# A change to a kernel

A Trainium2 kernel in raw Bass. Each change is traced through the code before it is run; then its result is given, and at the end why.

## The inputs

From the reference program:

~~~python
kernel_name = 'mk_xattn_ffn_d1_seqx_r4_89c59a'
~~~

The reference program's inputs, by name, type and shape:

~~~text
x: float32 [8, 256, 512]
ctx_2048: float32 [8, 256, 512]
mask_SxS2_bc0: bool [256, 256]
mask_BxS2_bk0: bool [8, 256]
L0_xattn_Wq: float32 [512, 512]
L0_xattn_bq: float32 [512]
L0_xattn_Wk: float32 [128, 512]
L0_xattn_bk: float32 [128]
L0_xattn_Wv: float32 [128, 512]
L0_xattn_bv: float32 [128]
L0_xattn_Wo: float32 [512, 512]
L0_xattn_bo: float32 [512]
L0_ffn_w1: float32 [2048, 512]
L0_ffn_b1: float32 [2048]
L0_ffn_ln_g: float32 [2048]
L0_ffn_ln_b: float32 [2048]
L0_ffn_w2: float32 [512, 2048]
L0_ffn_b2: float32 [512]
~~~

## The kernel

This version passes the check below. Parts that the changes do not touch are left out, as marked.

~~~python
from contextlib import ExitStack
import concourse.bass as bass
from concourse import mybir
ALU = mybir.AluOpType
ACT = mybir.ActivationFunctionType
AX = mybir.AxisListType
F32 = mybir.dt.float32
BF16 = mybir.dt.bfloat16
U8 = mybir.dt.uint8
I32 = mybir.dt.int32
I16 = mybir.dt.int16
P = 128
B, T, D = 8, 256, 512
TT = T // P
H, G, HD = 32, 8, 16
R = H // G
KD = D // P
INNER = 2048
KI = INNER // P
NC = INNER // 512
TERMS = [(0, 2), (0, 1), (0, 0), (1, 0), (2, 0), (1, 1)]
Q_TERMS = [slice(0, 3), slice(3, 6, 2), slice(4, 5)]
K_TERMS = [slice(2, 5), slice(1, 6, 4), slice(0, 1)]
ROWS_SPLIT = len(TERMS) * HD
ROW_MASK = ROWS_SPLIT
# ... lines 26 to 31 left out
QMIN = 1e-5
PT_SLOTS = 4
ROW_LOADS = 3
# ... lines 35 to 40 left out
def wait_for(eng, sem, value):
    if value > 0:
        eng.wait_ge(sem, value)
def build(nc, x, ctxT, mask_q, mask_k, mask_row0, pad, wq, wkv, wo, bq, bk, bv, bo,
          w1, b1, ln_g, ln_b, w2, b2, out):
    with ExitStack() as ctx:
# ... lines 47 to 52 left out
        wq_sb = sb("wq_sb", [P, KD, D])
        wkv_sb = sb("wkv_sb", [P, KD, 2 * P])
        wo_sb = sb("wo_sb", [P, R, D])
        w1t = sb("w1t", [P, KD, INNER], BF16)
        w2t = sb("w2t", [P, KI, D], BF16)
        bq_sb = sb("bq_sb", [P, R])
        bk_sb = sb("bk_sb", [P, 1])
        bv_sb = sb("bv_sb", [P, 4])
# ... lines 61 to 67 left out
        ones = sb("ones", [P, P])
# ... lines 69 to 74 left out
        wscale = sb("wscale", [P, 2])
# ... lines 76 to 80 left out
        ctx_sb = sb("ctx_sb", [P, KD, T])
        xnT = sb("xnT", [P, KD, T])
        rest = sb("rest", [P, R + 1, T])
        part = sb("part", [P, 3, R + 1, T], BF16)
        Q = sb("Q", [P, G, R, T], BF16)
        K = sb("K", [P, G, T], BF16)
# ... lines 87 to 128 left out
        mq_u8 = masks_u8[:, 0:2 * T].rearrange("p (t n) -> p t n", t=TT)
        mk_u8 = masks_u8[:, 2 * T:4 * T].rearrange("p (t n) -> p t n", t=TT)
        m0_u8 = masks_u8[:, 4 * T:5 * T]
        pad_u8 = masks_u8[0:B, 5 * T:6 * T]
        dcol = sb("dcol", [P, 1])
        wsum_c = sb("wsum_c", [P, 2, 4])
        wsum = sb("wsum", [P, 2])
# ... lines 136 to 139 left out
        bv_cols = x1[:, 0, 0, :].rearrange("p (j m) -> p j m", j=4)
        b1_in = o_raw[:, 0:16]
# ... lines 142 to 150 left out
        turned_back = ctx_sb[:].rearrange("p k t -> p (k t)")
        S0 = ps("S0", [P, R, T])
        S1 = ps("S1", [P, R, T])
        PV = ps("PV", [P, R, T])
        ST = [S0, S1]
        RING_1 = [S0, S1, PV]
        FF = ps("FF", [P, 2, 512])
# ... lines 158 to 163 stand in the diff
        last_rec = sb("last_rec", [P, 2, 16])
        q_d = nc.dram_tensor("q_d", (B, ROWS_SPLIT, G, R * T), BF16, kind="Internal").ap()
        k_d = nc.dram_tensor("k_d", (B, ROWS_SPLIT, G, T), BF16, kind="Internal").ap()
        m_d = nc.dram_tensor("m_d", (3, H * T), BF16, kind="Internal").ap()
        neg_d = nc.dram_tensor("neg_d", (B, G * T), BF16, kind="Internal").ap()
        b1_d = nc.dram_tensor("b1_d", (3, INNER), BF16, kind="Internal").ap()
        rec_d = nc.dram_tensor("rec_d", (PIECES, R, 512), F32, kind="Internal").ap()
        names = """w_kv w_q w_bias w_masks w_one w_bo w_two w_b1 c_ident c_table c_ones c_identb c_row c_vones c_const
        c_zero k_dif k_dcol k_flagp k_flag k_flag2 k_neg k_negd k_mneg k_flagi k_b1 k_b1d k_b1r k_bv k_bvp k_bo
# ... lines 173 to 179 stand in the diff
        xq_a xqT_ps inv_ps xqT_made inv_made f1_ps silu_made gelu_made mu_made sqd_made
        e_1 e_3 g_made y_made sq_made hmax_made
        l_1 l_2 l_4 l_5 l_7 l_8 d_1 d_2 d_4 d_5 d_7 d_8 hs_made hqT_ps hqT_made f2_ps
# ... lines 183 to 188 stand in the diff
                return b if 0 <= b < B else None
            for n in range(-1, B + 2):
# ... lines 191 to 210 stand in the diff
            weight_chunk(w1, 0)
            weight_chunk(w1, 1)
            def load_x(a):
                wait_for(sp, S["xnT_ps"], a)
                sp.dma_start(x_sb[:], x[a]).then_inc(S["x_in"], 16)
            def load_context(a):
                wait_for(sp, S["kv_ps"], a)
                sp.dma_start(ctx_sb[:], ctxT[a]).then_inc(S["ctx_in"], 16)
# ... lines 219 to 221 left out
            def part_out(a, n, into, terms, source, width, landed):
                rows = into[a].rearrange("(m d) g n -> m (d g) n", d=HD)[terms]
                m = rows.shape[0]
                sp.dma_start(rows.rearrange("m p n -> p m n"),
                             source.unsqueeze(1).broadcast_to([P, m, width])).then_inc(S[landed], 16)
            def query_parts(a):
                for n, (made, count) in enumerate((("q_made", 4), ("q2_made", 1), ("q3_made", 1))):
                    sp.wait_ge(S[made], count * (a + 1))
                    part_out(a, n, q_d, Q_TERMS[n], part[:, n, 0:R, :].rearrange("p r t -> p (r t)"), R * T, "q_out")
            def key_parts(a):
                for n, made in enumerate(("k_made", "k2_made", "k3_made")):
                    sp.wait_ge(S[made], a + 1)
                    part_out(a, n, k_d, K_TERMS[n], part[:, n, R, :], T, "k_out")
            def rows_back(a, half):
                if half == 0:
                    sp.wait_ge(S["q_out"], 48 * a + 48)
                    sp.wait_ge(S["k_out"], 48 * a + 48)
                wait_for(sp, S["s2_ps"], 16 * a - 8 + 8 * half)
                gs = slice(4 * half, 4 * half + 4)
                landed = S[f"rows_in{half}"]
                sp.dma_start(Q[0:ROWS_SPLIT, gs, :, :].rearrange("d g r t -> d (g r t)"),
                             q_d[a][:, gs, :].rearrange("d g n -> d (g n)")).then_inc(landed, 16)
                sp.dma_start(K[0:ROWS_SPLIT, gs, :].rearrange("d g t -> d (g t)"),
# ... lines 245 to 250 stand in the diff
                sp.wait_ge(S["m_out"], 16 * c + 16)
                sp.dma_start(Q[ROW_MAX:ROW_MAX + 3, :, :, :].rearrange("p g r t -> p (g r t)"),
                             m_d).then_inc(S["m_in"], 16)
            def denominators(c, piece):
                sp.wait_ge(S["o_made"], PIECES * c + piece + 1)
                cols = slice(512 * (piece % 2), 512 * (piece % 2) + 512)
# ... lines 257 to 262 left out
            def reciprocals(c):
# ... lines 264 to 267 left out
                for piece in range(PIECES):
                    rows, gs = 64 * (piece // 2), 2 * (piece % 2)
                    sp.dma_start(rec[rows:rows + 64, gs:gs + 2, :].rearrange("p g t -> p (g t)"),
                                 rec_d[piece].unsqueeze(0).broadcast_to([HD, R, 512])).then_inc(S["rec_in"], 16)
            def reciprocals_last(c):
# ... lines 273 to 277 left out
                for piece in range(2):
                    sp.dma_start(rec[first_half, 2 * piece:2 * piece + 2, :].rearrange("p g t -> p (g t)"),
                                 rec_d[piece].unsqueeze(0).broadcast_to([HD, R, 512])).then_inc(S["rec_in"], 16)
# ... lines 281 to 286 left out
            def store(t):
                if t < B - 1:
                    sp.wait_ge(S["out_made"], 2 * t + 2)
                    sp.dma_start(out[t], x1_of(t)).then_inc(S["out_stored"], 16)
                else:
                    for tok in range(TT):
                        sp.wait_ge(S["out_made"], 2 * t + tok + 1)
                        sp.dma_start(out[t][:, tok, :], x1_of(t)[:, tok, :]).then_inc(S["out_stored"], 16)
            def negatives():
                sp.wait_ge(S["k_neg"], 1)
                sp.dma_start(neg_d.rearrange("b (g t) -> b g t", g=G), negk).then_inc(S["k_negd"], 16)
# ... lines 298 to 305 stand in the diff
                sp.dma_start(b1_d.rearrange("c (p n) -> p c n", p=P), b1_part).then_inc(S["k_b1d"], 16)
                sp.wait_ge(S["k_b1d"], 16)
                sp.wait_ge(S["c_zero"], 2)
                for n, cb in enumerate(B1_PARTS):
                    sp.dma_start(b1_rows[n:n + 1, :], b1_d[cb:cb + 1, :]).then_inc(S["k_b1r"], 16)
            def second_weights():
# ... lines 312 to 314 left out
                for to, of in ((b2_bc, b2), (g_bc, ln_g), (b_bc, ln_b)):
                    sp.dma_start(to[:], of.partition_broadcast(P)).then_inc(S["w_two"], 16)
            def body(c, a, f, t):
                if c == B - 1:
# ... lines 319 to 324 left out
                    numerators_last(0)
# ... lines 326 to 345 stand in the diff
                    rows_back(a, 0)
                if c is not None:
# ... lines 348 to 350 left out
                    denominators(c, 3)
# ... lines 352 to 359 stand in the diff
                    second_weights()
# ... lines 361 to 365 left out
        def _(pool):
# ... lines 367 to 377 left out
            pool.memset(Q[96:ROWS_2, :, :, :].rearrange("p g r t -> p (g r t)").bitcast(F32), ONES_PAIR
                        ).then_inc(S["c_row"], 1)
# ... lines 380 to 385 left out
            def norm_1(a):
                pool.wait_ge(S["ln1_ve"], a + 1)
                tt(rs1[:, :, 1], rs1[:, :, 0], cst("-1/2"), ALU.pow, "ln1_rs")
            def norm_1_apply(a):
                pool.wait_ge(S["ln1_rs"], a + 1)
                for t in range(TT):
                    pool.tensor_scalar(x_sb[:, t, :], x_sb[:, t, :], mv1[:, t, 0:1], rs1[:, t, 1:2],
                                       ALU.subtract, ALU.mult).then_inc(S["xn_made"], 1)
            def divide(c):
                pool.wait_ge(S["rec_in"], 16 * PIECES * (c + 1))
                pool.wait_ge(S["num_in"], 128 * c + 128)
                tt(num[:], num[:], rec[:], ALU.mult, "on_made")
# ... lines 398 to 401 left out
            def residual(c):
                if at_start(c):
                    pool.wait_ge(S["k_bo"], 1)
                pool.wait_ge(S["xr_in"], 16 * c + 16)
                tt(xb_sb[:], xb_sb[:], bo_bc[:].unsqueeze(1).broadcast_to([P, TT, D]), ALU.add, "xb_made")
# ... lines 407 to 427 left out
            def scale_2(t):
                pool.wait_ge(S["d_1"], t + 1)
# ... lines 430 to 446 stand in the diff
                    scale_2(t)
                    residual_2(f)
                    residual(c)
# ... lines 450 to 469 left out
                if f is not None:
# ... lines 471 to 482 stand in the diff
                    mean_3(f, 0)
# ... lines 484 to 486 left out
        def _(pe):
            def mask_flag():
                pe.wait_ge(S["c_ones"], 1)
# ... lines 490 to 534 stand in the diff
            def project_kv(a):
# ... lines 536 to 555 stand in the diff
                if n < 2:
                    wait_for(pe, S["pt_made"], 16 * (a - 1) + 15 + n)
                elif n == 2:
                    wait_for(pe, S["o_made"], PIECES * a)
                else:
                    pe.wait_ge(S["max_made"], 16 * a + n - 2)
                to = RING_1[n % 3]
                for r in range(R):
# ... lines 564 to 567 left out
                    last = pe.matmul(to[:, r, :], Q[0:ROWS_1, g, r, t * P:(t + 1) * P],
                                     K[0:ROWS_1, g, :], start=not masked, stop=True)
                last.then_inc(S["s1_ps"], 1)
            def turn_max(c):
                pe.wait_ge(S["m_f"], c + 1)
                for t in range(TT):
                    last = pe.transpose(
                        S0[:, 0, 0:T // 2].bitcast(BF16)[0:3 * H, t * P:(t + 1) * P],
                        mpart[:, t, :, :].rearrange("p c h -> p (c h)"), identb[:])
                last.then_inc(S["mT_ps"], 1)
            def scores_2(c, n, masked):
# ... lines 579 to 583 left out
                for pair in range(2):
# ... lines 585 to 588 left out
                    last = pe.matmul(where, K[0:ROWS_2, g, kt * P:(kt + 1) * P],
                                     Q[0:ROWS_2, g, 2 * pair:2 * pair + 2, :], start=not masked, stop=True)
                last.then_inc(S["s2_ps"], 1)
            def values(c, n):
                g, kt = n // TT, n % TT
                pe.wait_ge(S["pt_made"], 16 * c + n + 1)
                if n == 0:
                    pe.wait_ge(S["v_placed"], c + 1)
                    wait_for(pe, S["x1_made"], 2 * c)
                if n in (8, 12):
                    pe.wait_ge(S["o_made"], PIECES * c + n // 4 - 1)
                for r in range(R):
                    last = pe.matmul(PV[32 * r:32 * r + 32, g % 4, :], vaug[:, c % 2, kt, g, :],
                                     PT[:, n % PT_SLOTS, r, :], start=(kt == 0), stop=(kt == TT - 1),
                                     skip_group_check=True)
                last.then_inc(S["pv_made"], 1)
            def project_out(f, t, c):
                if at_start(f):
                    pe.wait_ge(S["w_one"], 16)
                if t == 0 and f < B - 1:
                    pe.wait_ge(S["on_made"], f + 1)
                    pe.wait_ge(S["o_made"], PIECES * (f + 1))
                    pe.wait_ge(S["max_made"], 16 * c + 15)
# ... lines 612 to 615 left out
                for g in range(R):
                    last = pe.matmul(PVw[:, 512 * t:512 * (t + 1)], num[:, g, t * P:(t + 1) * P],
                                     wo_sb[:, g, :], start=(g == 0), stop=(g == R - 1))
                last.then_inc(S["wo_ps"], 1)
            def turn_xq(f, a):
# ... lines 621 to 631 left out
                for k in range(KD):
                    for t in range(TT):
                        last = pe.transpose(
# ... lines 635 to 638 left out
                for t in range(TT):
                    last = pe.transpose(FF[:, 1, 0:T // 2].bitcast(BF16)[:, t * P:(t + 1) * P],
# ... lines 641 to 676 left out
            def turn_hq(t, n, f):
# ... lines 678 to 684 left out
                for k in range(8):
                    last = pe.transpose(FF[:, n % 2, :].bitcast(BF16)[:, k * P:(k + 1) * P],
                                        h_low[:, tok, (8 * half + k) * P:(8 * half + k + 1) * P], identb[:])
                last.then_inc(S["hqT_ps"], 1)
            def turn_hq_last(t, n):
# ... lines 690 to 693 left out
                for k in range(8):
                    last = pe.transpose(S1w[:, 512 * half:512 * half + 512].bitcast(BF16)[:, k * P:(k + 1) * P],
                                        source[:, tok, (8 * half + k) * P:(8 * half + k + 1) * P], identb[:])
                last.then_inc(S["hqT_ps"], 1)
            def layer_2_last(t, tok):
                pe.wait_ge(S["hqT_made"], 4 * t + (2 * tok + 2 if t == B - 1 else 4))
                if t > B - 3:
                    pe.wait_ge(S["out_made"], 2 * t + tok - 1)
                for k in range(KI):
                    last = pe.matmul(S0w[:, 512 * tok:512 * tok + 512], hqT[:, k, tok * P:(tok + 1) * P], w2t[:, k, :],
                                     start=(k == 0), stop=(k == KI - 1))
                last.then_inc(S["f2_ps"], 1)
            def layer_2(t, n, f):
                tok, quarter = n // 4, n % 4
                if at_start(t) and n == 0:
                    pe.wait_ge(S["w2_done"], 1)
                if quarter == 0:
                    pe.wait_ge(S["hqT_made"], 4 * t + 4)
                    pe.wait_ge(S["silu_made"], 8 * f + 7 + tok)
                for k in range(quarter * KI // 4, (quarter + 1) * KI // 4):
                    last = pe.matmul(FF[:, tok, :], hqT[:, k, tok * P:(tok + 1) * P], w2t[:, k, :],
                                     start=(k == 0), stop=(k == KI - 1))
# ... lines 716 to 737 stand in the diff
                        scores_2(c, 2 * g + 1, masked)
# ... lines 739 to 748 left out
                    turn_hq(t, 3, f)
# ... lines 750 to 755 stand in the diff
                        layer_2(t, n - 8, f)
            def last_body_of(c, f, t, masked):
                if c is not None:
# ... lines 759 to 761 left out
                    for g in range(G + 1):
                        if g < G:
# ... lines 764 to 800 left out
            def batches(masked):
# ... lines 802 to 844 stand in the diff
                wait_for(act, S["pv_made"], 16 * c + n - PT_SLOTS + 1)
                act.activation(PT[:, n % PT_SLOTS, :, :], ST[n % 2][:], ACT.Exp, scale=0.25
                               ).then_inc(S["pt_made"], 1)
            def values_out(c, piece):
                act.wait_ge(S["pv_made"], 16 * c + 4 * piece + 4)
                if at_start(c):
# ... lines 851 to 854 left out
                if c == 2:
# ... lines 856 to 863 stand in the diff
                                   ).then_inc(S["w_abs"], 1)
            def silu(f, n):
                t, c = n // NC, n % NC
                act.wait_ge(S["f1_ps"], 8 * f + n + 1)
                if n == 0:
                    act.wait_ge(S["b_4"], f + 1)
                    if at_start(f):
# ... lines 871 to 873 left out
                act.activation(h_of(f)[:, t, c * 512:(c + 1) * 512], FF[:, n % 2, :], ACT.Silu,
                               scale=s2[:, 7, t:t + 1]).then_inc(S["silu_made"], 1)
            def gelu(f, t):
                act.wait_ge(S["silu_made"], 8 * f + 4 * t + 4)
# ... lines 878 to 931 left out
            def body(c, a, f, t):
# ... lines 933 to 953 stand in the diff
                        if n in (5, 9, 13):
                            values_out(c, (n - 5) // 4)
                    values_out(c, 3)
                if at_start(c):
                    weight_abs_sum(1)
# ... lines 959 to 967 left out
        def _(dve):
            dve.memset(table_call[:], 0.0).then_inc(S["c_table"], 1)
            dve.memset(ones[:], 1.0).then_inc(S["c_ones"], 1)
            def masks():
                dve.wait_ge(S["w_masks"], 64)
# ... lines 973 to 989 left out
            def key_masks():
                dve.wait_ge(S["k_flagp"], 1)
                dve.tensor_scalar(flag_f[:, 0:1], PV[:, 0, 0:1], 0.5, None, ALU.is_gt).then_inc(S["k_flag"], 1)
# ... lines 993 to 996 left out
                dve.scalar_tensor_tensor(out=negf, in0=m0_u8[0:B, :], scalar=flag_f[0:B, 1:2], in1=pad_u8,
                                         op0=ALU.mult, op1=ALU.add).then_inc(S["k_flag2"], 1)
                dve.wait_ge(S["k_flag2"], 1)
                dve.tensor_scalar(negk, negf.unsqueeze(1).broadcast_to([B, G, T]), -BIG, None, ALU.mult
                                  ).then_inc(S["k_neg"], 1)
                dve.tensor_copy(flag_i[:], flag_f[:, 0:1]).then_inc(S["k_flagi"], 1)
            def weight_total(n):
                dve.wait_ge(S["w_abs"], 4 * n + 4)
# ... lines 1005 to 1011 stand in the diff
                                  ).then_inc(S["w_z"], 1)
                dve.reciprocal(winv[:, n:n + 1], wscale[:, n:n + 1]).then_inc(S["w_inv"], 1)
# ... lines 1014 to 1021 left out
            def output_bias():
                dve.wait_ge(S["w_bo"], 16)
                dve.wait_ge(S["k_bvp"], 1)
                dve.tensor_tensor(bo_bc[:], FF[:, 0, :], bo_bc[:], ALU.add).then_inc(S["k_bo"], 1)
            def carry():
                dve.memset(carrier[:], 0.0).then_inc(S["carried"], 1)
            def norm_1(a):
                dve.wait_ge(S["x_in"], 16 * a + 16)
                for t in range(TT):
                    dve.bn_stats(ln1[:, t, :], x_sb[:, t, :]).then_inc(S["ln1_st"], 1)
                dve.wait_ge(S["ln1_st"], 2 * a + 2)
                carry()
                for t in range(TT):
# ... lines 1035 to 1042 stand in the diff
            def query_rests(a):
# ... lines 1044 to 1050 stand in the diff
                wait_for(dve, S["q_out"], 48 * a)
                dve.tensor_scalar(part[:, 1, 0:R, :], rest[:, 0:R, :], 1.0, None, ALU.mult
                                  ).then_inc(S["q2_made"], 1)
                dve.wait_ge(S["q2_made"], a + 1)
                dve.tensor_tensor(part[:, 2, 0:R, :], rest[:, 0:R, :], part[:, 1, 0:R, :], ALU.subtract
# ... lines 1056 to 1062 stand in the diff
                wait_for(dve, S["k_out"], 48 * a)
                dve.tensor_scalar(part[:, 1, R, :], rest[:, R, :], 1.0, None, ALU.mult).then_inc(S["k2_made"], 1)
                dve.wait_ge(S["k2_made"], a + 1)
                dve.tensor_tensor(part[:, 2, R, :], rest[:, R, :], part[:, 1, R, :], ALU.subtract
                                  ).then_inc(S["k3_made"], 1)
            def maximum(a, n):
                g, t = n // TT, n % TT
                dve.wait_ge(S["s1_ps"], 16 * a + n + 1)
                dve.tensor_reduce(negm[:, t, R * g:R * g + R], RING_1[n % 3][:], AX.X, ALU.max, negate=True
                                  ).then_inc(S["max_made"], 1)
            def maximum_parts(c):
                dve.wait_ge(S["max_made"], 16 * c + 16)
# ... lines 1075 to 1345 left out
            def body(c, a, f, t):
# ... lines 1347 to 1352 left out
                if t == B - 1:
# ... lines 1354 to 1368 stand in the diff
                    shift(t, 0)
                if f is not None:
                    residual_1(f, 0)
# ... lines 1372 to 1379 stand in the diff
                    residual_1(f, 1)
                    norm_2(f)
# ... lines 1382 to 1393 stand in the diff
                    weight_scale(1)
# ... lines 1395 to 1403 left out
                if t is not None:
# ... lines 1405 to 1412 stand in the diff
                for n in range(16):
                    if t is not None and n == 15:
                        residual_2(t, 1)
                    if a is not None:
                        maximum(a, n)
                    if t is not None and n == 11:
# ... lines 1419 to 1424 stand in the diff
def _layouts(x, ctx_2048, mask_SxS2_bc0, mask_BxS2_bk0, L0_xattn_Wq, L0_xattn_bq, L0_xattn_Wk,
# ... lines 1426 to 1429 left out
    wk = np.asarray(L0_xattn_Wk).reshape(G, HD, D).transpose(1, 0, 2).reshape(P, D)
# ... lines 1431 to 1469 left out
~~~

## The check

Each version is built for the chip and then run in the instruction-level simulator with its race detector on. The run must end, and the outputs must be finite and agree with the reference within bounds. A version can fail by a data race, a semaphore race, a deadlock, NaN or inf, wrong values, a read of memory that it has not written, or a refusal by the build. The simulator fills memory that was never written with NaN and refuses most reads of bytes that still belong to an earlier tile. The race detector takes semaphore waits and drains, with what follows from them, as order. Queue order serves between TensorE's matmuls and transposes, except in the row-tile case below; on another engine it does not order a compute instruction's write after an earlier compute instruction's read, whatever the distance. It also counts as data races, when nothing orders them, two engines on one PSUM bank and 32-partition quadrant, reads included; two matmuls from different row tiles of one tiling mode into one bank and quadrant; and two Pool instructions in which different Q7 cores both read or both write the same 16 partitions, the cores being counted from each operand's start partition. A wait on an engine's compute instruction covers its earlier compute instructions. Most reads of SBUF or PSUM bytes last written under another tensor's name are refused, padding included.

## Change 1, to the kernel above

~~~diff
--- before.py
+++ after.py
@@ -158,6 +158,12 @@
         PVw = PV[:, :, :].rearrange("p r t -> p (r t)")
         FFw = FF[:, :, :].rearrange("p r t -> p (r t)")
         FFr = FFw.rearrange("p (r t) -> p r t", r=R)
+        def front_of(w):
+            return S0[:, :, :] if w == 1 else FFr
+        def front_flat(w):
+            return S0[:, :, :].rearrange("p r t -> p (r t)") if w == 1 else FFw
+        def pair_of(a):
+            return S1[:, :, :].rearrange("p r t -> p (r t)") if a < 2 else FFw
         S0w = S0[:, :, :].rearrange("p r t -> p (r t)")
         S1w = S1[:, :, :].rearrange("p r t -> p (r t)")
         first_half = slice(0, 64)
@@ -173,7 +179,7 @@
         w_chunk0 w_chunk1 w_chunk2 w_chunk3 w_z carried w_abs w_sum w_tot w_mean w_inv w_step w1_done w2_done
         x_in ctx_in xr_in xb_made ln1_st ln1_mv ln1_ve ln1_rs xn_made xnT_ps xnT_made
         kv_ps k_made v_placed q_ps q_made r1q_made q2_made q3_made r1k_made k2_made k3_made
-        q_out k_out rows_in0 rows_in1
+        q_out k_out rows_first rows_in0 rows_in1
         s1_ps max_made m_a m_b m_c m_d1 m_e m_f mT_ps mT_made m_out m_in
         s2_ps pt_made pv_made o_made num_in den_in denr rec_out rec_in on_made wo_ps x1_made
         ln2_st ln2_mv x1b_made a_1 a_2 hn_made amax_made b_1 b_2 b_3 b_4 b_5 b_6 b_7 b_8 b_9
@@ -183,6 +189,8 @@
         out_made out_stored
         v_turned v_rec v_scaled v_back num_last""".split()
         S = {n: sem(n) for n in names}
+        def weight_sum_ps(n):
+            return PV[:, 0, 0:1] if n == 0 else FF[:, 1, 1:2]
         block = ctx.enter_context(nc.Block())
         def over_batches(body):
             def valid(b):
@@ -191,20 +199,14 @@
                 body(valid(n), valid(n + 1), valid(n - 1), valid(n - 2))
         def at_start(b):
             return b == 0
+        def next_front(a):
+            return a + 1 if a is not None and a + 1 < B else None
         @block.sync
         def _(sp):
             sp.dma_start(x_sb[:], x[0]).then_inc(S["x_in"], 16)
-            sp.dma_start(wq_sb[:], wq).then_inc(S["w_q"], 16)
             sp.dma_start(ctx_sb[:], ctxT[0]).then_inc(S["ctx_in"], 16)
             sp.dma_start(wkv_sb[:], wkv).then_inc(S["w_kv"], 16)
-            sp.dma_start(bq_sb[:], bq).then_inc(S["w_bias"], 16)
-            sp.dma_start(bk_sb[:], bk).then_inc(S["w_bias"], 16)
-            sp.dma_start(bv_sb[:], bv).then_inc(S["w_bias"], 16)
-            sp.dma_start(mq_u8, mask_q).then_inc(S["w_masks"], 16)
-            sp.dma_start(mk_u8, mask_k).then_inc(S["w_masks"], 16)
-            sp.dma_start(m0_u8, mask_row0.partition_broadcast(P)).then_inc(S["w_masks"], 16)
-            sp.dma_start(pad_u8, pad).then_inc(S["w_masks"], 16)
-            sp.dma_start(b1_in, b1.rearrange("o (p n) -> (o p) n", p=P)).then_inc(S["w_b1"], 16)
+            sp.dma_start(wq_sb[:], wq).then_inc(S["w_q"], 16)
             def weight_chunk(w, n):
                 cols = slice(2048 * n, 2048 * n + 2048)
                 sp.dma_start(work[:, cols], w[:, cols]).then_inc(S[f"w_chunk{n}"], 16)
@@ -245,6 +247,16 @@
                              k_d[a][:, gs, :].rearrange("d g n -> d (g n)")).then_inc(landed, 16)
                 sp.dma_start(K[ROW_MASK:ROW_MASK + 1, gs, :].rearrange("p g t -> p (g t)"),
                              neg_d[a:a + 1, 4 * T * half:4 * T * half + 4 * T]).then_inc(landed, 16)
+            def rows_back_first():
+                sp.wait_ge(S["q_out"], 48)
+                sp.wait_ge(S["k_out"], 48)
+                for gs, landed in ((slice(0, 2), "rows_first"), (slice(2, 4), "rows_in0"), (slice(4, 8), "rows_in1")):
+                    sp.dma_start(Q[0:ROWS_SPLIT, gs, :, :].rearrange("d g r t -> d (g r t)"),
+                                 q_d[0][:, gs, :].rearrange("d g n -> d (g n)")).then_inc(S[landed], 16)
+                    sp.dma_start(K[0:ROWS_SPLIT, gs, :].rearrange("d g t -> d (g t)"),
+                                 k_d[0][:, gs, :].rearrange("d g n -> d (g n)")).then_inc(S[landed], 16)
+                    sp.dma_start(K[ROW_MASK:ROW_MASK + 1, gs, :].rearrange("p g t -> p (g t)"),
+                                 neg_d[0:1, T * gs.start:T * gs.stop]).then_inc(S[landed], 16)
             def maxima(c):
                 sp.wait_ge(S["mT_made"], c + 1)
                 sp.dma_start(m_d.rearrange("c (h t) -> (c h) t", h=H), mT[:]).then_inc(S["m_out"], 16)
@@ -298,8 +310,6 @@
                 sp.wait_ge(S["k_negd"], 16)
                 sp.wait_ge(S["c_row"], 2)
             def weights_and_biases():
-                weight_chunk(w1, 2)
-                weight_chunk(w1, 3)
                 sp.dma_start(wo_sb[:], wo).then_inc(S["w_one"], 16)
                 sp.dma_start(bo_bc[:], bo.partition_broadcast(P)).then_inc(S["w_bo"], 16)
                 sp.wait_ge(S["k_b1"], 3)
@@ -326,20 +336,33 @@
                     numerators_last(1)
                     store(t)
                     return
-                if a is not None and a + 1 < B:
-                    load_x(a + 1)
+                if at_start(a):
+                    load_context(1)
+                    load_x(1)
+                    key_parts(0)
+                    load_x(2)
+                    query_parts(0)
+                    negatives()
+                    rows_back_first()
+                    weight_chunk(w1, 2)
+                    weight_chunk(w1, 3)
+                    query_parts(1)
+                    key_parts(1)
+                    weights_and_biases()
+                    return
+                w = next_front(a)
+                if w is not None and w + 1 < B:
+                    load_x(w + 1)
                 if c is not None:
                     maxima(c)
-                if a is not None:
-                    query_parts(a)
+                if w is not None:
+                    query_parts(w)
                 if a is not None and a + 1 < B:
                     load_context(a + 1)
-                if a is not None:
+                if a is not None and a > 1:
                     key_parts(a)
                 if c is not None:
                     load_residual(c)
-                if at_start(a):
-                    negatives()
                 if c is not None:
                     denominators(c, 0)
                 if a is not None:
@@ -352,8 +375,6 @@
                     numerators(c, 1)
                 if a is not None:
                     rows_back(a, 1)
-                if at_start(a):
-                    weights_and_biases()
                 if c is not None:
                     reciprocals(c)
                 if at_start(c):
@@ -430,17 +451,22 @@
                 tt(s3[:, 5, :], s3[:, 4, :], cst("-1/2"), ALU.pow, "d_2")
             def body(c, a, f, t):
                 if at_start(a):
-                    norm_1(a)
-                    pool.wait_ge(S["ln1_rs"], 1)
+                    pool.wait_ge(S["c_row"], 2)
                     pool.memset(vaug[:], 1.0).then_inc(S["c_vones"], 1)
+                    norm_1(0)
                     pool.wait_ge(S["c_vones"], 1)
                     pool.memset(inv6[:], 0.0).then_inc(S["c_zero"], 1)
                     pool.wait_ge(S["c_zero"], 1)
                     pool.memset(b1_rows[:].bitcast(F32), 0.0).then_inc(S["c_zero"], 1)
                     pool.wait_ge(S["c_zero"], 2)
+                    norm_1(1)
                     pool.wait_ge(S["k_neg"], 1)
                     pool.wait_ge(S["w_bias"], 48)
                     tt(bv_cols, bv_sb[:].unsqueeze(2).broadcast_to([P, 4, P]), cst("1", (P, 4, P)), ALU.mult, "k_bv")
+                    norm_1(2)
+                    norm_1_apply(2)
+                    return
+                w = next_front(a)
                 if c == B - 1:
                     norm_3(t)
                     norm_2(f)
@@ -471,12 +497,15 @@
                     norm_2(f)
                 if t is not None:
                     scale_2(t)
-                if a is not None and a + 1 < B:
-                    norm_1(a + 1)
-                    norm_1_apply(a + 1)
+                if w is not None and w + 1 < B:
+                    norm_1(w + 1)
+                    norm_1_apply(w + 1)
                 if f is not None and c is not None:
                     residual_2(f)
-                if c is not None:
+                if at_start(c):
+                    divide(c)
+                    residual(c)
+                elif c is not None:
                     residual(c)
                     divide(c)
                 if f is not None:
@@ -490,45 +519,51 @@
                 pe.wait_ge(S["k_dcol"], 1)
                 pe.matmul(PV[:, 0, 0:1], ones[:], dcol[:], start=True, stop=True).then_inc(S["k_flagp"], 1)
             def weight_sum(n, a):
-                pe.wait_ge(S["k_made"], a + 1)
-                pe.wait_ge(S["r1k_made"], a + 1)
-                pe.wait_ge(S["v_placed"], a + 1)
+                if n == 0:
+                    pe.wait_ge(S["max_made"], 16)
+                else:
+                    pe.wait_ge(S["k_made"], a + 1)
+                    pe.wait_ge(S["r1k_made"], a + 1)
+                    pe.wait_ge(S["v_placed"], a + 1)
                 pe.wait_ge(S["w_sum"], n + 1)
-                pe.matmul(FF[:, 1, n:n + 1], ones[:], wsum[:, n:n + 1], start=True, stop=True
+                pe.matmul(weight_sum_ps(n), ones[:], wsum[:, n:n + 1], start=True, stop=True
                           ).then_inc(S["w_tot"], 1)
-            def output_bias():
-                pe.wait_ge(S["k_bv"], 1)
-                pe.wait_ge(S["w_one"], 16)
-                pe.wait_ge(S["w_mean"], 2)
-                for j in range(4):
-                    last = pe.matmul(FF[:, 0, :], bv_cols[:, j, :], wo_sb[:, j, :], start=(j == 0), stop=(j == 3))
-                last.then_inc(S["k_bvp"], 1)
+            def output_bias(j):
+                if j == 0:
+                    pe.wait_ge(S["k_bv"], 1)
+                    pe.wait_ge(S["w_one"], 16)
+                    pe.wait_ge(S["q_made"], 12)
+                    pe.wait_ge(S["r1q_made"], 12)
+                last = pe.matmul(FF[:, 0, :], bv_cols[:, j, :], wo_sb[:, j, :], start=(j == 0), stop=(j == 3))
+                if j == 3:
+                    last.then_inc(S["k_bvp"], 1)
             def turn_x(a):
                 if at_start(a):
                     pe.wait_ge(S["c_ident"], 2)
                 pe.wait_ge(S["xn_made"], 2 * a + 2)
-                wait_for(pe, S["silu_made"], 8 * (a - 2))
-                wait_for(pe, S["out_made"], 2 * (a - 3))
-                if a == 1:
-                    pe.wait_ge(S["k_made"], 1)
-                    pe.wait_ge(S["r1k_made"], 1)
-                    pe.wait_ge(S["v_placed"], 1)
+                wait_for(pe, S["silu_made"], 8 * (a - 3))
+                wait_for(pe, S["out_made"], 2 * (a - 4))
                 if a == 2:
+                    pe.wait_ge(S["q_made"], 4)
+                    pe.wait_ge(S["r1q_made"], 4)
+                if a == 3:
                     pe.wait_ge(S["k_bo"], 1)
-                if a == 3:
+                if a == 4:
                     pe.wait_ge(S["w_mean"], 4)
+                to = front_of(a)
                 for k in range(KD):
                     for t in range(TT):
-                        last = pe.transpose(FFr[:, k, t * P:(t + 1) * P],
+                        last = pe.transpose(to[:, k, t * P:(t + 1) * P],
                                             x_sb[:, t, k * P:(k + 1) * P], ident[:])
                 last.then_inc(S["xnT_ps"], 1)
-            def project_q(a):
+            def project_q(a, rs=range(R)):
                 if at_start(a):
                     pe.wait_ge(S["w_q"], 16)
                 pe.wait_ge(S["xnT_made"], a + 1)
-                for r in range(R):
+                to = front_of(a)
+                for r in rs:
                     for k in range(KD):
-                        last = pe.matmul(FFr[:, r, :], wq_sb[:, k, r * P:(r + 1) * P], xnT[:, k, :],
+                        last = pe.matmul(to[:, r, :], wq_sb[:, k, r * P:(r + 1) * P], xnT[:, k, :],
                                          start=(k == 0), stop=(k == KD - 1))
                     if r % 2 == 1:
                         last.then_inc(S["q_ps"], 1)
@@ -536,20 +571,37 @@
                 if at_start(a):
                     pe.wait_ge(S["w_kv"], 16)
                 pe.wait_ge(S["ctx_in"], 16 * a + 16)
-                pe.wait_ge(S["q_made"], 4 * a + 4)
-                pe.wait_ge(S["r1q_made"], 4 * a + 4)
+                if a == 1:
+                    pe.wait_ge(S["k_made"], 1)
+                    pe.wait_ge(S["r1k_made"], 1)
+                    pe.wait_ge(S["v_placed"], 1)
+                elif 1 < a < B - 1:
+                    pe.wait_ge(S["q_made"], 4 * a + 8)
+                    pe.wait_ge(S["r1q_made"], 4 * a + 8)
+                elif a > 1:
+                    pe.wait_ge(S["silu_made"], 8 * (a - 2))
+                    pe.wait_ge(S["out_made"], 2 * (a - 3))
+                to = pair_of(a)
                 for k in range(KD):
-                    pe.matmul(FFw[:, 0:T], wkv_sb[:, k, 0:P], ctx_sb[:, k, :],
+                    pe.matmul(to[:, 0:T], wkv_sb[:, k, 0:P], ctx_sb[:, k, :],
                               start=(k == 0), stop=(k == KD - 1))
                 for t in range(TT):
                     for k in range(KD):
-                        last = pe.matmul(FFw[:, 512 + t * P:512 + (t + 1) * P],
+                        last = pe.matmul(to[:, 512 + t * P:512 + (t + 1) * P],
                                          ctx_sb[:, k, t * P:(t + 1) * P], wkv_sb[:, k, P:2 * P],
                                          start=(k == 0), stop=(k == KD - 1))
                 last.then_inc(S["kv_ps"], 1)
             def scores_1(a, n, masked):
                 g, t = n // TT, n % TT
-                if n == 0:
+                if a == 0 and n == 0:
+                    pe.wait_ge(S["rows_first"], 16 * ROW_LOADS)
+                    pe.wait_ge(S["q_made"], 8)
+                    pe.wait_ge(S["r1q_made"], 8)
+                if a == 0 and n == 1:
+                    pe.wait_ge(S["k_made"], 2)
+                    pe.wait_ge(S["r1k_made"], 2)
+                    pe.wait_ge(S["v_placed"], 2)
+                if n == (0 if a > 0 else 4):
                     pe.wait_ge(S["rows_in0"], 16 * ROW_LOADS * (a + 1))
                 if n == 8:
                     pe.wait_ge(S["rows_in1"], 16 * ROW_LOADS * (a + 1))
@@ -716,22 +768,21 @@
                 if quarter == 3:
                     last.then_inc(S["f2_ps"], 1)
             def body_of(c, a, f, t, masked):
-                if a is not None:
-                    turn_x(a)
+                w = next_front(a) if c != 0 else None
+                if w is not None:
+                    turn_x(w)
                 if f is not None:
                     project_out(f, 0, c)
                 if c is not None:
                     turn_max(c)
-                if a is not None:
-                    project_q(a)
+                if w is not None:
+                    project_q(w)
                 if f is not None:
                     project_out(f, 1, c)
-                if a is not None:
+                if a is not None and a > 1:
                     project_kv(a)
                 if at_start(c) or at_start(f):
                     weight_sum(c, a)
-                if at_start(c):
-                    output_bias()
                 for g in range(G + 1):
                     if c is not None and g < G:
                         scores_2(c, 2 * g, masked)
@@ -750,6 +801,8 @@
                 for n in range(16):
                     if a is not None:
                         scores_1(a, n, masked)
+                    if at_start(c) and n in (3, 5, 7, 9):
+                        output_bias((n - 3) // 2)
                     if f is not None and n < 8:
                         layer_1(f, n, t)
                     if t is not None and n >= 8:
@@ -802,43 +855,61 @@
                 pe.wait_ge(S["c_identb"], 1)
                 for n in range(16):
                     scores_1(0, n, masked)
+                    if n == 2:
+                        turn_x(2)
+                    if n in (5, 8, 11, 14):
+                        project_q(2, [(n - 5) // 3])
                 def body(c, a, f, t):
                     if a is None:
                         last_body_of(c, f, t, masked)
                     elif not at_start(a):
                         body_of(c, a, f, t, masked)
                 over_batches(body)
+            project_kv(0)
             turn_x(0)
+            project_q(0)
             mask_flag()
-            project_q(0)
-            project_kv(0)
+            turn_x(1)
+            project_q(1)
+            project_kv(1)
             pe.wait_ge(S["k_flagi"], 1)
             first_body(pe.value_load(flag_i[0:1, 0:1], min_val=0, max_val=1))
         @block.scalar
         def _(act):
+            act.dma_start(bk_sb[:], bk).then_inc(S["w_bias"], 16)
+            act.dma_start(bq_sb[:], bq).then_inc(S["w_bias"], 16)
+            act.dma_start(mq_u8, mask_q).then_inc(S["w_masks"], 16)
+            act.dma_start(mk_u8, mask_k).then_inc(S["w_masks"], 16)
+            act.dma_start(m0_u8, mask_row0.partition_broadcast(P)).then_inc(S["w_masks"], 16)
+            act.dma_start(pad_u8, pad).then_inc(S["w_masks"], 16)
+            act.dma_start(b1_in, b1.rearrange("o (p n) -> (o p) n", p=P)).then_inc(S["w_b1"], 16)
+            act.dma_start(bv_sb[:], bv).then_inc(S["w_bias"], 16)
             act.wait_ge(S["c_table"], 1)
             act.activation(table_call[:, 1:2], table_call[:, 0:1], ACT.Exp)
             def turned_x(a):
                 act.wait_ge(S["xnT_ps"], a + 1)
-                act.copy(xnT[:].rearrange("p k t -> p (k t)"), FFw).then_inc(S["xnT_made"], 1)
+                act.copy(xnT[:].rearrange("p k t -> p (k t)"), front_flat(a)).then_inc(S["xnT_made"], 1)
             def queries(a, bank):
                 act.wait_ge(S["q_ps"], 2 * a + bank + 1)
                 if at_start(a):
                     act.wait_ge(S["w_bias"], 48)
                 wait_for(act, S["q_out"], 48 * a)
                 for r in range(2 * bank, 2 * bank + 2):
-                    act.activation(part[:, 0, r, :], FFr[:, r, :], ACT.Identity, bias=bq_sb[:, r:r + 1]
+                    act.activation(part[:, 0, r, :], front_of(a)[:, r, :], ACT.Identity, bias=bq_sb[:, r:r + 1]
                                    ).then_inc(S["q_made"], 1)
             def keys_and_values(a):
                 act.wait_ge(S["kv_ps"], a + 1)
                 wait_for(act, S["k_out"], 48 * a)
-                act.activation(part[:, 0, R, :], FFw[:, 0:T], ACT.Identity, bias=bk_sb[:, 0:1]
+                if at_start(a):
+                    act.wait_ge(S["w_bias"], 48)
+                act.activation(part[:, 0, R, :], pair_of(a)[:, 0:T], ACT.Identity, bias=bk_sb[:, 0:1]
                                ).then_inc(S["k_made"], 1)
                 if at_start(a):
                     act.wait_ge(S["c_vones"], 1)
-                wait_for(act, S["pv_made"], 16 * (a - 1))
+                if a > 1:
+                    act.wait_ge(S["pv_made"], 16 * (a - 1))
                 act.copy(vaug[:, a % 2, :, :, 0:HD],
-                         FFw[:, 512:512 + TT * P].rearrange("p (t g d) -> p t g d", t=TT, g=G)
+                         pair_of(a)[:, 512:512 + TT * P].rearrange("p (t g d) -> p t g d", t=TT, g=G)
                          ).then_inc(S["v_placed"], 1)
             def exps(c, n):
                 act.wait_ge(S["s2_ps"], 16 * c + n + 1)
@@ -856,8 +927,8 @@
                     act.wait_ge(S["w2_done"], 1)
                 half, at = piece // 2, 512 * (piece % 2)
                 act.copy(o_half(c, half)[:, at:at + 512], PVw[:, at:at + 512]).then_inc(S["o_made"], 1)
-            def weight_abs_sum(n):
-                for k in range(4):
+            def weight_abs_sum(n, chunks=range(4)):
+                for k in chunks:
                     act.wait_ge(S[f"w_chunk{k}"], 16 * n + 16)
                     act.activation(PT[:, k, :, :].rearrange("p r t -> p (r t)").bitcast(BF16),
                                    work[:, 2048 * k:2048 * k + 2048], ACT.Abs, accum_out=wsum_c[:, n, k:k + 1]
@@ -933,21 +1004,31 @@
                 if a is None:
                     last_body(c, f, t)
                     return
-                if a is not None:
-                    turned_x(a)
+                if at_start(a):
+                    keys_and_values(0)
+                    for b in range(2):
+                        turned_x(b)
+                        queries(b, 0)
+                        queries(b, 1)
+                    keys_and_values(1)
+                    weight_abs_sum(0, range(2))
+                    turned_x(2)
+                    weight_abs_sum(0, range(2, 4))
+                    return
+                w = next_front(a)
+                if w is not None and c > 0:
+                    turned_x(w)
                 if t is not None:
                     squares(t, 0)
-                if a is not None:
-                    queries(a, 0)
-                    queries(a, 1)
+                if w is not None:
+                    queries(w, 0)
+                    queries(w, 1)
                 if t is not None and a is not None:
                     squares(t, 1)
                 if c is not None:
                     act.activation(table_call[:, 1:2], table_call[:, 0:1], ACT.Exp)
-                if a is not None:
+                if a is not None and a > 1:
                     keys_and_values(a)
-                if at_start(a):
-                    weight_abs_sum(0)
                 if c is not None:
                     for n in range(16):
                         exps(c, n)
@@ -1005,7 +1086,7 @@
                 dve.tensor_reduce(wsum[:, n:n + 1], wsum_c[:, n, :], AX.X, ALU.add).then_inc(S["w_sum"], 1)
             def weight_scale(n):
                 dve.wait_ge(S["w_tot"], n + 1)
-                dve.tensor_scalar(wscale[:, n:n + 1], FF[:, 1, n:n + 1], 1.0 / (D * INNER), QMIN,
+                dve.tensor_scalar(wscale[:, n:n + 1], weight_sum_ps(n), 1.0 / (D * INNER), QMIN,
                                   ALU.mult, ALU.max).then_inc(S["w_mean"], 2)
                 dve.wait_ge(S["w_mean"], 2 * n + 2)
                 dve.tensor_scalar(wz[:, n:n + 1], wscale[:, n:n + 1], 1.0 / 127.0, None, ALU.mult
@@ -1035,8 +1116,8 @@
                     dve.bn_aggr(mv1[:, t, :], ln1[:, t, :]).then_inc(S["ln1_mv"], 1)
                 dve.wait_ge(S["ln1_mv"], 2 * a + 2)
                 dve.tensor_scalar(rs1[:, :, 0], mv1[:, :, 1], EPS, None, ALU.add).then_inc(S["ln1_ve"], 1)
-            def norm_1_apply_first():
-                dve.wait_ge(S["ln1_rs"], 1)
+            def norm_1_apply(a):
+                dve.wait_ge(S["ln1_rs"], a + 1)
                 for t in range(TT):
                     dve.tensor_scalar(x_sb[:, t, :], x_sb[:, t, :], mv1[:, t, 0:1], rs1[:, t, 1:2],
                                       ALU.subtract, ALU.mult).then_inc(S["xn_made"], 1)
@@ -1044,7 +1125,7 @@
                 for r in range(R):
                     if r % 2 == 0:
                         dve.wait_ge(S["q_made"], 4 * a + r + 2)
-                    dve.scalar_tensor_tensor(out=rest[:, r, :], in0=FFr[:, r, :], scalar=bq_sb[:, r:r + 1],
+                    dve.scalar_tensor_tensor(out=rest[:, r, :], in0=front_of(a)[:, r, :], scalar=bq_sb[:, r:r + 1],
                                              in1=part[:, 0, r, :], op0=ALU.add, op1=ALU.subtract
                                              ).then_inc(S["r1q_made"], 1)
                 dve.wait_ge(S["r1q_made"], 4 * a + 4)
@@ -1056,7 +1137,7 @@
                                   ).then_inc(S["q3_made"], 1)
             def key_rests(a):
                 dve.wait_ge(S["k_made"], a + 1)
-                dve.scalar_tensor_tensor(out=rest[:, R, :], in0=FFw[:, 0:T], scalar=bk_sb[:, 0:1],
+                dve.scalar_tensor_tensor(out=rest[:, R, :], in0=pair_of(a)[:, 0:T], scalar=bk_sb[:, 0:1],
                                          in1=part[:, 0, R, :], op0=ALU.add, op1=ALU.subtract
                                          ).then_inc(S["r1k_made"], 1)
                 dve.wait_ge(S["r1k_made"], a + 1)
@@ -1354,15 +1435,28 @@
                     last_values(t)
                     return
                 if at_start(a):
-                    norm_1(a)
-                    norm_1_apply_first()
+                    norm_1(0)
+                    norm_1_apply(0)
                     masks()
+                    key_rests(0)
+                    norm_1(1)
+                    norm_1_apply(1)
+                    query_rests(0)
                     key_masks()
+                    norm_1(2)
+                    query_rests(1)
+                    key_rests(1)
+                    for n in range(16):
+                        maximum(0, n)
+                    return
+                w = next_front(a)
                 if c is not None:
                     maximum_parts(c)
                 if t is not None:
                     spread_3(t)
                     gain(t, 0)
+                if at_start(c):
+                    weight_total(0)
                 if c is not None:
                     max_rows(c)
                 if t is not None:
@@ -1372,8 +1466,8 @@
                 if t is not None:
                     gain(t, 1)
                     shift(t, 1)
-                if a is not None:
-                    query_rests(a)
+                if w is not None:
+                    query_rests(w)
                 if t is not None:
                     maximum_2(t, 0)
                 if f is not None:
@@ -1382,12 +1476,10 @@
                 if t is not None:
                     power_2(t)
                     maximum_2(t, 1)
-                if a is not None:
+                if a is not None and a > 1:
                     key_rests(a)
                 if at_start(c):
-                    weight_total(0)
                     weight_scale(0)
-                    output_bias()
                     quantise_weight(0, w1t[:].rearrange("p k n -> p (k n)"), "w1_done")
                 if at_start(f):
                     weight_total(1)
@@ -1405,8 +1497,8 @@
                     scale_2(t)
                 if f is not None:
                     turn_1(f)
-                if a is not None and a + 1 < B:
-                    norm_1(a + 1)
+                if w is not None and w + 1 < B:
+                    norm_1(w + 1)
                 if t is not None:
                     for n in range(4):
                         turn_2(t, n)
@@ -1419,6 +1511,8 @@
                         residual_2(t, 0)
                     if c is not None and n == 2:
                         reciprocal(c)
+                    if at_start(c) and n == 12:
+                        output_bias()
             over_batches(body)
 _INPUTS = ["x", "ctxT", "mask_q", "mask_k", "mask_row0", "pad", "wq", "wkv", "wo", "bq", "bk", "bv", "bo",
            "w1", "b1", "ln_g", "ln_b", "w2", "b2"]
~~~

### Trace

1. The diff, in order.
 - `front_of`/`front_flat`: S0 for batch 1, else FF. `pair_of`: S1 for a < 2, else FF.
 - New semaphore `rows_first`.
 - `weight_sum_ps(0)` moves the first weight total from FF to `PV[:, 0, 0:1]`.
 - `next_front(a)` = a+1 while below B.
 - SP: small loads move to the ACT queue; a new first body; `rows_back_first` splits the loads into g 0:2, 2:4, 4:8.
 - Pool: norms 0, 1, 2 come early; `divide(0)` precedes `residual(0)`.
 - PE: `weight_sum(0)` waits `max_made`; `output_bias(j)` is spread over n = 3, 5, 7, 9 and drops `w_mean`; `turn_x`, `project_kv` get new waits; the prologue handles batches 0, 1 and 2.
 - ACT and DVE: first bodies rewritten; `weight_total(0)`, `weight_scale(0)` and `output_bias` separated.

2. Does the new prologue deadlock? PE runs `project_kv(0)` (S1), `turn_x(0)` and `project_q(0)` (FF), `mask_flag` (PV), `turn_x(1)` and `project_q(1)` (S0), `project_kv(1)` (S1). ACT runs `keys_and_values(0)`, then x and queries 0 and 1, then keys 1. `queries(1)` waits `q_out` 48, sent by SP's `query_parts(0)`, which follows `load_x(2)`; that waits `xnT_ps` 2. `turn_x(1)` needs `xn_made` 4 from DVE `norm_1_apply(1)`, which precedes `query_rests(0)` and needs only `x_in` 32 and Pool's `norm_1(1)`. Pool's `norm_1(1)` stands before its `k_neg` wait. No cycle appears.

3. Are the moved PSUM buffers free when rewritten? `project_kv(1)` onto S1 waits `k_made` 1, `r1k_made` 1, `v_placed` 1: both readers. `scores_1(0,0)` onto S0 waits `q_made` 8 and `r1q_made` 8; `scores_1(0,1)` onto S1 waits `k_made` 2, `r1k_made` 2, `v_placed` 2. `turn_x(2)` onto FF waits `q_made` 4 and `r1q_made` 4. `scores_1(0,2)` onto PV follows PE's `k_flagi` wait; DVE incremented that after reading the flag column. Each is covered.

4. Is SBUF reuse ordered? `turned_x(1)` rewrites xnT after `xnT_ps` 2, and `turn_x(1)` follows `project_q(0)` on PE. `rest` at a=1 is rewritten after `q_made` 6; ACT made that after `q_out` 48, which needed `q3_made` 1. `mv1` for batch 2 follows `x_in` 48, hence `xnT_ps` 2 and DVE's own apply. The `xn_made` increments pass from DVE (4) to Pool (2) through `ln1_ve` 3. These close.

5. Row loads: three per semaphore give `rows_first` = 48, `rows_in0` = 48, `rows_in1` = 48. n=0..3 uses g 0 and 1, n=4 waits 48, n=8 waits 48. For a=1 the target is 96, reached by `rows_back`. Counts match `16 * ROW_LOADS`.

6. Middle trip, c=1, a=2, w=3. `turn_x(3)` waits `k_bo`; `project_kv(2)` waits `q_made` 16 and `r1q_made` 16, the last reads of batch 3's queries in FF. For a=7, w is None, and `project_kv(7)` waits `silu_made` 40 and `out_made` 8, matching an FF whose last users were layers of f=4 and t=3. Covered.

7. Body c=0, a=1: who protects PV after the first weight total? `weight_sum(0, 1)` waits `max_made` 16 and `w_sum` 1, then writes `PV[:, 0, 0:1]`: bank 0 of PV, all 128 partitions. The scores ring is finished with PV, so the write is safe.

8. The reader is DVE: `dve.tensor_scalar(wscale[:, n:n + 1], weight_sum_ps(n), ...).then_inc(S["w_mean"], 2)`. Its place in DVE's body is `maximum_parts(0)`, `weight_total(0)`, `max_rows(0)`, `query_rests(2)`, then `weight_scale(0)`.

9. The next PE writer of that bank is `values(0, 0)`: `PV[32 * r:32 * r + 32, 0, :]`, g=0, columns 0:256 of bank 0, quadrants 0 to 3. It even covers column 0. Its printed waits are `pt_made` ≥ 1, `v_placed` ≥ 1, and `x1_made` ≥ 0, which is dropped. Does any of them follow the DVE read?

10. `v_placed` 1 dates from the prologue. `pt_made` 1 comes from `exps(0, 0)`, whose waits are `s2_ps` 1 and a nonpositive `pv_made`. Before it ACT ran `queries(2, ...)` and the table call, which wait `q_ps` and `q_out` 96, i.e. batch 1's DVE parts. None is after `weight_scale(0)`.

11. `s2_ps` 1 comes from `scores_2(0, 0)`. Its wait lines are left out; the visible chain for the maximum rows is `m_in`, from SP's `maxima(0)` after `mT_made` 1. If `mT_made` comes from `max_rows(0)`, that is ahead of `query_rests(2)` and `weight_scale(0)` on DVE. An increment by an earlier DVE instruction says nothing about a later one.

12. Did the earlier code carry the order? PE's `output_bias()` stood right after `weight_sum` and contained `pe.wait_ge(S["w_mean"], 2)`, before any scores or values. The new `output_bias(j)` waits `k_bv`, `w_one`, `q_made` 12, `r1q_made` 12 and is called at n=3 of the later `scores_1` loop, after the values. The remaining printed PE `w_mean` wait is `a == 4`, value 4, far later. So the printed lines leave the DVE read of PV and the TensorE write of PV unordered.

13. Could timing hide it? `maxima` takes two DMAs at about 2 µs each, while DVE has six operations of `query_rests(2)` before the read, so either may come first. Between two engines the detector takes only waits and drains, with what follows from them, as order. The Trainium skill's PSUM page says two engines on the same bank and quadrant at once raise `PSUM_COLLISION`, and that semaphores must guard by bank and quadrant.

14. Remaining places. `output_bias(0..3)` into FF bank 0 follows the batch-2 query readers; DVE reads it at n == 12 after `k_bvp`. PE at n=9 needs `max_made` 23, reached before n=12, so no cycle. `bv_cols` lies in x1, whose later batch-0 write follows `wo_ps`, after those matmuls. `residual(0)` waits `k_bo`; `divide(0)` ahead of it needs `rec_in`, which does not depend on the residual.

15. Weighing: handovers of S0, S1 and FF carry waits, and no cycle was found. The open place is PV bank 0 between `weight_scale(0)` on DVE and `values(0, 0)` on PE, whose former `w_mean` guard is gone. Only an unprinted wait in `scores_2` or in the loop's left-out lines could order it. The forecast is a data race.

Verdict before the run: it fails with a data race (chance of passing: 17 in 100).

### Result

The version failed with a data race.

~~~text
PsumBankConflict: PSUM bank conflict (core 0): PE WRITE(PV) and the earlier DVE READ(PV) both use PSUM bank 4, partitions 0-31, and nothing orders them: the earlier instruction is DVE instruction #87 and engine PE is only synchronized with DVE instructions through #80.
Prior Instruction I-9025 : DVE TensorScalarPtr out=[dt.float32@wscale_set:[[2, 128], [1, 1]]] in=[dt.float32@PV_set:[[1024, 128], [1, 1]], 0.00000095367431640625, 0.00001] op0=AluOpType.mult reverse0=False op1=AluOpType.max reverse1=False apply_transpose=False is_tensor_scalar_addr=False is_scalar_tensor_tensor=False is_tensor_tensor_scan=False negate_second_output=False  update:S[w_mean]+=2
Current Instruction I-4759 :  PE Matmult wait:S[v_placed]>=1 out=[dt.float32@PV_set:[[1024, 32], [1, 256]]] in=[dt.float32@PT_set:[[4096, 128], [1, 256]], dt.float32@vaug_set:[[1024, 128], [1, 32]]] start_tensor_calc=True stop_tensor_calc=False tile_size=(128, 32) tile_position=(0, 0) 
~~~

## Why change 1 failed

Another version passed the same check. Against the failing version:

~~~diff
--- before.py
+++ after.py
@@ -647,6 +647,8 @@
                 if n == 0:
                     pe.wait_ge(S["v_placed"], c + 1)
                     wait_for(pe, S["x1_made"], 2 * c)
+                    if at_start(c):
+                        pe.wait_ge(S["w_mean"], 2)
                 if n in (8, 12):
                     pe.wait_ge(S["o_made"], PIECES * c + n // 4 - 1)
                 for r in range(R):
~~~

The change moves the first weight total from FF to `PV[:, 0, 0:1]`. DVE reads it in `weight_scale(0)`: the `TensorScalarPtr` I-9025, which increments `w_mean` by 2. The next PE work on that bank is `values(0, 0)`, whose first matmul, I-4759, writes 256 columns of PV on partitions 0-31. Its printed waits at c = 0 are `pt_made` 1 and `v_placed` 1; `x1_made` 0 is dropped. `v_placed` 1 dates from the prologue. The message says that PE is synchronized with DVE only through #80, while the read is #87; `query_rests(2)` and `weight_scale(0)` stand after `max_rows(0)` on DVE.

The earlier code carried the order through `pe.wait_ge(S["w_mean"], 2)` in `output_bias()`, which ran before the values loop. The change drops that wait and moves the matmuls into the `scores_1` loop.

The rule, from the check and the PSUM page: two engines on one bank and 32-partition quadrant must be ordered by a semaphore.

The repair adds `pe.wait_ge(S["w_mean"], 2)` under `at_start(c)` in `values`. The increment comes from the read itself, so this cures the race.

A run on a chip could go wrong where the two overlap: the page gives `PSUM_COLLISION`, wrong reads and status 1004. Even without a collision in time, an early matmul overwrites column 0 before the total is read. Not run on a chip.

The trace in hindsight. The forecast was right. Steps 8 to 12 decided it: the DVE read of `weight_sum_ps(0)`, the write by `values(0, 0)`, and the dropped `w_mean` wait. The message names that pair, with `v_placed` ≥ 1 as the matmul's wait.

Step 6 holds: the body of `project_kv(7)` has f = 5 and t = 4, but their layers come after it there, so the last users of FF are the layers of the previous body, f = 4 and t = 3, which the waits 40 and 8 cover. Step 2 is too narrow where it says that DVE's `norm_1_apply(1)` "needs only x_in 32 and Pool's norm_1(1)": on DVE it also stands behind `masks()` and `key_rests(0)`, which wait for `w_masks` 64 and `k_made` 1; no cycle follows from that.

Step 11 rested on left-out lines of `scores_2` and `max_rows`; the result settles that nothing in them orders the read. The passing version supports the closings of steps 2 to 5 under the check.

To carry over. When a change moves a PSUM result to another bank and also moves or rewrites a block that held a wait, check which wait now orders the reader of that result before the next TensorE write of the new bank.
